# Per-tile MLP down projection, final layer norm and output store for the last batch

A Trainium2 kernel in raw Bass, reviewed for correctness before it was run.

## The reference

~~~python
import numpy as np
import jax
import jax.numpy as jnp
def _softmax(x, axis=-1):
    return jax.nn.softmax(x, axis=axis)
def _gelu(x):
    return jax.nn.gelu(x, approximate=True)
def _silu(x):
    return jax.nn.silu(x)
def _sigmoid(x):
    return jax.nn.sigmoid(x)
def _layernorm(x, axis=-1, eps=1e-05):
    m = jnp.mean(x, axis=axis, keepdims=True)
    v = jnp.var(x, axis=axis, keepdims=True)
    return (x - m) / jnp.sqrt(v + eps)
def _scatter_add(tgt, idx, src, axis=0):
    return tgt.at[idx].add(src)
def _segment_sum(src, seg, n):
    return jax.ops.segment_sum(src, seg, n)
kernel_name = 'mk_seq_postln_d1_jaxref_r8_8ce2a7'
def setup_inputs(seed: int=0):
    np.random.seed(seed)
    _w = jnp.asarray
    def _L0_attn_setup():
        import jax, jax.numpy as jnp
        import numpy as np
        H = 16
        def _split_heads(x, h):
            B, T, D = x.shape
            return x.reshape(B, T, h, D // h).transpose(0, 2, 1, 3)
        key = jax.random.key(seed)
        ks = jax.random.split(key, 7)
        B, T, D = (2, 256, 256)
        s = 0.02
        return {'x': jax.random.normal(ks[0], (B, T, D), dtype=jnp.float32), 'Wq1': jax.random.normal(ks[1], (D, D), dtype=jnp.float32) * s, 'Wq2': jax.random.normal(ks[2], (D, D), dtype=jnp.float32) * s, 'Wk': jax.random.normal(ks[3], (D, D), dtype=jnp.float32) * s, 'Wv': jax.random.normal(ks[4], (D, D), dtype=jnp.float32) * s, 'Wlam': jax.random.normal(ks[5], (D, H), dtype=jnp.float32) * s, 'Wo': jax.random.normal(ks[6], (D, D), dtype=jnp.float32) * s}
    _L0_attn_in = _L0_attn_setup()
    def _L0_ffn_setup():
        import jax, jax.numpy as jnp
        import numpy as np
        HIDDEN = 256
        INTER = 1024
        MOE_INTER = 128
        N_ROUTED = 8
        NUM_LOCAL = 8
        TOP_K = 2
        B, S = (4, 256)
        def _mlp(x, gw, uw, dw):
            g = x @ gw.T
            u = x @ uw.T
            return g * jax.nn.sigmoid(g) * u @ dw.T
        key = jax.random.key(seed)
        ks = jax.random.split(key, 8)
        std = 0.02
        return {'hidden_states': jax.random.normal(ks[0], (B, S, HIDDEN), jnp.float32), 'router_weight': jax.random.normal(ks[1], (N_ROUTED, HIDDEN), jnp.float32) * std, 'sh_gate': jax.random.normal(ks[2], (INTER, HIDDEN), jnp.float32) * std, 'sh_up': jax.random.normal(ks[3], (INTER, HIDDEN), jnp.float32) * std, 'sh_down': jax.random.normal(ks[4], (HIDDEN, INTER), jnp.float32) * std, 'r_gate': jax.random.normal(ks[5], (MOE_INTER, HIDDEN), jnp.float32) * std, 'r_up': jax.random.normal(ks[6], (MOE_INTER, HIDDEN), jnp.float32) * std, 'r_down': jax.random.normal(ks[7], (HIDDEN, MOE_INTER), jnp.float32) * std}
    _L0_ffn_in = _L0_ffn_setup()
    _d = {'L0_attn_x': _L0_attn_in['x'], 'L0_attn_Wq1': _L0_attn_in['Wq1'], 'L0_attn_Wq2': _L0_attn_in['Wq2'], 'L0_attn_Wk': _L0_attn_in['Wk'], 'L0_attn_Wv': _L0_attn_in['Wv'], 'L0_attn_Wlam': _L0_attn_in['Wlam'], 'L0_attn_Wo': _L0_attn_in['Wo'], 'L0_ffn_router_weight': _L0_ffn_in['router_weight'], 'L0_ffn_sh_gate': _L0_ffn_in['sh_gate'], 'L0_ffn_sh_up': _L0_ffn_in['sh_up'], 'L0_ffn_sh_down': _L0_ffn_in['sh_down'], 'L0_ffn_r_gate': _L0_ffn_in['r_gate'], 'L0_ffn_r_up': _L0_ffn_in['r_up'], 'L0_ffn_r_down': _L0_ffn_in['r_down']}
    _x0 = _d['L0_attn_x']
    _d['L0_attn_x'] = jax.random.normal(jax.random.fold_in(jax.random.key(seed), 1), (8, 256, 256), dtype=_x0.dtype)
    del _x0
    return _d
def reference(L0_attn_x, L0_attn_Wq1, L0_attn_Wq2, L0_attn_Wk, L0_attn_Wv, L0_attn_Wlam, L0_attn_Wo, L0_ffn_router_weight, L0_ffn_sh_gate, L0_ffn_sh_up, L0_ffn_sh_down, L0_ffn_r_gate, L0_ffn_r_up, L0_ffn_r_down):
    def _L0_attn_ref(x, Wq1, Wq2, Wk, Wv, Wlam, Wo):
        import jax, jax.numpy as jnp
        import numpy as np
        H = 16
        def _split_heads(x, h):
            B, T, D = x.shape
            return x.reshape(B, T, h, D // h).transpose(0, 2, 1, 3)
        B, T, D = x.shape
        d = D // H
        q1 = _split_heads(x @ Wq1, H)
        q2 = _split_heads(x @ Wq2, H)
        k = _split_heads(x @ Wk, H)
        v = _split_heads(x @ Wv, H)
        q = jnp.concatenate([q1, q2], axis=1)
        k2 = jnp.repeat(k, 2, axis=1)
        v2 = jnp.repeat(v, 2, axis=1)
        scale = 1.0 / jnp.sqrt(jnp.asarray(d, dtype=x.dtype))
        scores = jnp.einsum('bhqd,bhkd->bhqk', q, k2) * scale
        causal = jnp.tril(jnp.ones((T, T), dtype=bool))
        scores = jnp.where(causal, scores, jnp.finfo(scores.dtype).min)
        p = jax.nn.softmax(scores, axis=-1)
        y = jnp.einsum('bhqk,bhkd->bhqd', p, v2)
        y1, y2 = (y[:, :H], y[:, H:])
        lam = jax.nn.sigmoid(x @ Wlam).transpose(0, 2, 1)[..., None]
        y = y1 - lam * y2
        y = y.transpose(0, 2, 1, 3).reshape(B, T, D)
        return y @ Wo
    def _L0_ffn_ref(hidden_states, router_weight, sh_gate, sh_up, sh_down, r_gate, r_up, r_down):
        import jax, jax.numpy as jnp
        import numpy as np
        HIDDEN = 256
        INTER = 1024
        MOE_INTER = 128
        N_ROUTED = 8
        NUM_LOCAL = 8
        TOP_K = 2
        B, S = (4, 256)
        def _mlp(x, gw, uw, dw):
            g = x @ gw.T
            u = x @ uw.T
            return g * jax.nn.sigmoid(g) * u @ dw.T
        Bsz, Seq, H = hidden_states.shape
        x = hidden_states.reshape(-1, H)
        logits = x.astype(jnp.float32) @ router_weight.astype(jnp.float32).T
        topk_vals, topk_idx = jax.lax.top_k(logits, TOP_K)
        topk_w = jax.nn.softmax(topk_vals, axis=-1)
        slot_mask = (topk_idx < NUM_LOCAL).astype(topk_w.dtype)
        comb_w = jnp.sum(topk_w * slot_mask, axis=-1).astype(x.dtype)
        shared = _mlp(x, sh_gate, sh_up, sh_down)
        routed = _mlp(x, r_gate, r_up, r_down) * comb_w[:, None]
        return (shared + routed).reshape(Bsz, Seq, H)
    x = L0_attn_x
    x = _layernorm(x + _L0_attn_ref(x, L0_attn_Wq1, L0_attn_Wq2, L0_attn_Wk, L0_attn_Wv, L0_attn_Wlam, L0_attn_Wo), axis=-1)
    x = _layernorm(x + _L0_ffn_ref(x, L0_ffn_router_weight, L0_ffn_sh_gate, L0_ffn_sh_up, L0_ffn_sh_down, L0_ffn_r_gate, L0_ffn_r_up, L0_ffn_r_down), axis=-1)
    return x
_drawn_inputs = setup_inputs
def setup_inputs(seed=0):
    import zlib
    import numpy as np
    out = dict(_drawn_inputs(seed))
    spreads = {}
    factors = {'L0_attn_Wq1': 8.0,
     'L0_attn_Wq2': 8.0,
     'L0_attn_Wk': 8.0,
     'L0_attn_Wv': 3.24,
     'L0_attn_Wlam': 8.0,
     'L0_attn_Wo': 3.257,
     'L0_ffn_router_weight': 64.0,
     'L0_ffn_r_gate': 4.858,
     'L0_ffn_r_up': 4.773,
     'L0_ffn_r_down': 4.764,
     'L0_ffn_sh_gate': 3.593,
     'L0_ffn_sh_up': 3.556,
     'L0_ffn_sh_down': 3.549}
    for name, (base, spread) in spreads.items():
        noise = np.random.default_rng([zlib.crc32(name.encode()), seed]).standard_normal(out[name].shape)
        drawn = base * np.exp(spread * noise) if base else spread * noise
        out[name] = jnp.asarray(drawn.astype(out[name].dtype))
    for name, factor in factors.items():
        out[name] = (out[name] * factor).astype(out[name].dtype)
    return out
~~~

## The kernel before

This version passed the check below.

Parts that the change does not touch are left out, as marked.

~~~python
from contextlib import ExitStack
import concourse.bass as bass
from concourse import mybir
P = 128
B, T, D = 8, 256, 256
HEADS = 16
HEAD_DIM = D // HEADS
QHEADS = 2 * HEADS
INTER, MOE_INTER, ROUTED = 1024, 128, 8
TT = T // P
DK = D // P
FF_UNITS = (INTER + MOE_INTER) // P
SHARED_UNITS = INTER // P
QK_BLOCKS = 3 * D // P
Q_BLOCKS = 2 * D // P
QK_JOBS = QK_BLOCKS // 2
Q_JOBS = Q_BLOCKS // 2
BLOCK_HEADS = P // HEAD_DIM
PROJ_COLS = 4 * D + HEADS
Q_PARTS = (0, 0, 0, 1, 1, 2)
K_PARTS = (0, 1, 2, 0, 1, 0)
SLOTS = len(Q_PARTS)
K_RUNS = ((5, 1), (3, 2), (0, 3))
STACK_LOADS = SLOTS + len(K_RUNS)
STACK_ROWS = SLOTS * HEAD_DIM
MAX_PARTS = 2
GROUPS = 8
CONSTS = 6
ROUTER_STEPS = 5
NEWTON = 3
LN_STEPS = 2 * TT + 3 + (TT + 1) * NEWTON
NORM1_STEPS = LN_STEPS + 1
V_COLS = 32
RING = 3
STACKS = 2
X_SLOTS = 3
REST_SLOTS = 2
HALF = P // 2
Q_TILES = T // HALF
KEY_BLOCKS = D // P
S_TILE_HEADS = (8, 4, 2, 2)
S_JOBS = tuple((i, j) for i, heads in enumerate(S_TILE_HEADS) for j in range(HEADS // heads))
S_UNITS = len(S_JOBS)
T_UNITS = 3 * GROUPS
DOWN_CHUNKS = 4
QK_AT = (3, 6, 10)
X1T_AT, ROUTER_AT, LOGIT_AT = 11, 15, 19
SHARED_AT, ROUTED_AT = (1, 5, 8, 12), 18
FF_FIRST, FF_MAX, FF_Y0, FF_Y1 = 0, range(1, 4), 7, 8
FF_SCORES = {1: 4, 3: 5, 5: 6}
PROJ_CHUNKS = QK_JOBS + 1
W_PROJ = PROJ_CHUNKS
W_OUT = W_PROJ + 1
W_ROUTER = W_OUT + 1
SCALE = float(HEAD_DIM) ** -0.5
NEG = -3.0e38
EPS = 1e-5
RSQRT_SEED = float(0x5F3759DF - 0x400000)
# ... lines 59 to 62 left out
ALU = mybir.AluOpType
ACT = mybir.ActivationFunctionType
AX_X = mybir.AxisListType.X
def build_layer(nc, x, xT, w_proj, w_out, w_gu, w_down, w_router, out):
    with ExitStack() as ctx:
        def sb(name, shape, dt=F32):
            return ctx.enter_context(nc.sbuf_tensor(name, shape, dt))
        def sem(name):
            return ctx.enter_context(nc.semaphore(name))
        scratch = nc.dram_tensor("qk_parts_dram", [3, HEAD_DIM, BLOCK_HEADS, QK_JOBS, 2 * T], BF16, kind="Internal").ap()
# ... lines 73 to 109 left out
        comb = sb("comb", [P, 6, TT])
        mlp_out = sb("mlp_out", [P, 2 * TT, D])
        shared_out, routed_out = mlp_out[:, 0:TT, :], mlp_out[:, TT:2 * TT, :]
        prob_flat = prob[:, :, :, :].rearrange("p a b c -> p (a b c)")
        wp_raw = prob_flat[:, 0:DK * PROJ_COLS].rearrange("p (k n) -> p k n", k=DK)
        wo_raw, wr_raw = xz[1][:, :, :], xz[2][:, :, 0:P]
        gu_cols = 2 * FF_UNITS * P
        yv_cols = GROUPS * T
        GU_PIECES = ((1, slice(0, gu_cols), prob_flat[:, DK * PROJ_COLS:DK * PROJ_COLS + gu_cols]),
                     (0, slice(0, yv_cols), yv[:, :, :].rearrange("p g t -> p (g t)")),
                     (0, slice(yv_cols, gu_cols), mlp_out[:, RING, 0:gu_cols - yv_cols]))
        DOWN_PIECES = ((slice(0, RING), mlp_out[:, 0:RING, :]), (slice(RING, 2 * RING), gate_t[:, :, :]),
                       (slice(2 * RING, FF_UNITS), h_full[:, :, :]))
        W_GATE_UP = len(GU_PIECES)
        W_DOWN = W_GATE_UP + len(DOWN_PIECES)
        def proj_chunk(c):
            return slice(c * 2 * P, (c + 1) * 2 * P if c < QK_JOBS else PROJ_COLS)
        ring = [ctx.enter_context(nc.psum_tensor(f"ring{k}", [P, 512], F32)) for k in range(RING)]
        ybank = [ctx.enter_context(nc.psum_tensor(f"ybank{k}", [P, 512], F32)) for k in range(2)]
        misc = ctx.enter_context(nc.psum_tensor("misc", [P, 512], F32))
        ff = [ctx.enter_context(nc.psum_tensor(f"ff{k}", [P, 512], F32)) for k in range(2)]
        xt_loaded, x_loaded = sem("xt_loaded"), sem("x_loaded")
        wp_loaded = [sem(f"wp{c}_loaded") for c in range(PROJ_CHUNKS)]
        wo_loaded, wr_loaded = sem("wo_loaded"), sem("wr_loaded")
        wg_loaded = [sem(f"wg{n}_loaded") for n in range(len(GU_PIECES))]
        wd_loaded = [sem(f"wd{n}_loaded") for n in range(len(DOWN_PIECES))]
        parts_stored = [sem(f"parts{p}_stored") for p in range(3)]
        stack_loaded, max_loaded, out_stored = sem("stack_loaded"), sem("max_loaded"), sem("out_stored")
        consts_made, const_step = sem("consts_made"), sem("const_step")
        w_hi_done, w_lo_done = sem("w_hi_done"), sem("w_lo_done")
        mlp_w_hi_done, mlp_w_lo_done = sem("mlp_w_hi_done"), sem("mlp_w_lo_done")
        xt_hi_done, xt_lo_done = sem("xt_hi_done"), sem("xt_lo_done")
        qk_full, qk_raw_done, qk_h_done, qk_rest_done, qk_m_done, qk_l_done = (sem(n) for n in ("qk_full", "qk_raw_done", "qk_h_done", "qk_rest_done", "qk_m_done", "qk_l_done"))
        v_full, v_copied, v_done = sem("v_full"), sem("v_copied"), sem("v_done")
        s_full, max_done = sem("s_full"), sem("max_done")
        maxT_full, max_h_done, max_l_done = sem("maxT_full"), sem("max_h_done"), sem("max_l_done")
        t_full, exp_done, causal_done, pv_full, yv_done = (sem(n) for n in ("t_full", "exp_done", "causal_done", "pv_full", "yv_done"))
        y1_full, y2_full, y1_done, y2_done, y_done = (sem(n) for n in ("y1_full", "y2_full", "y1_done", "y2_done", "y_done"))
        yT_full, yT_hi_done, yT_lo_done, wo_full, z1_done = (sem(n) for n in ("yT_full", "yT_hi_done", "yT_lo_done", "wo_full", "z1_done"))
        x1_done, x1T_full, x1T_hi_done, x1T_lo_done = (sem(n) for n in ("x1_done", "x1T_full", "x1T_hi_done", "x1T_lo_done"))
        attn_step = sem("attn_step")
        gu_full, gate_th_done, gate_done, h_done, h_hi_done, h_lo_done = (sem(n) for n in ("gu_full", "gate_th_done", "gate_done", "h_done", "h_hi_done", "h_lo_done"))
        logitT_full, logitT_done, logit_full, top_done, top_exp_done = (sem(n) for n in ("logitT_full", "logitT_done", "logit_full", "top_done", "top_exp_done"))
        shared_full, routed_full, z2_shared_done, z2_done, out_done = (sem(n) for n in ("shared_full", "routed_full", "z2_shared_done", "z2_done", "out_done"))
        shared_copied, routed_copied = sem("shared_copied"), sem("routed_copied")
        router_step, norm2_step = sem("router_step"), sem("norm2_step")
        ATTN_STEPS = 1 + 3 * TT + NORM1_STEPS
        def is_first(b):
            return b == 0
        def rest_slot(b, n):
            return rest[:, (b * QK_JOBS + n) % REST_SLOTS, :]
        def s_job(u):
            i, j = S_JOBS[u]
            heads = S_TILE_HEADS[i]
            return i, range(j * heads, (j + 1) * heads), (i + 1) * HALF
        def spot(column):
            return divmod(column, Q_JOBS)
        def psum_order(ap):
            return ap.rearrange("p (h i t) -> p h i t", h=2, i=Q_TILES)
        def part_order(p, n):
            view = "p (i h t) -> p h i t" if n < Q_JOBS else "p (h i t) -> p h i t"
            return parts[:, p, n, :].rearrange(view, h=2, i=Q_TILES)
        def qk_bank(b, n):
            return (ybank[0], ybank[1], misc if is_first(b) else ybank[0])[n]
        block = ctx.enter_context(nc.Block())
        @block.sync
        def _(sp):
            def load_xt(b):
                if not is_first(b):
                    sp.wait_ge(xt_hi_done, b)
                    sp.wait_ge(xt_lo_done, b)
                sp.dma_start(xt_raw[:, :, :], xT[b].rearrange("(k p) t -> p k t", p=P)).then_inc(xt_loaded, 16)
            def store_part(b, n, p):
                sp.wait_ge((qk_h_done, qk_m_done, qk_l_done)[p], b * QK_JOBS + n + 1)
                sp.dma_start(scratch[p].rearrange("d r n t -> r d n t")[:, :, n, :], parts[:, p, n, :]).then_inc(parts_stored[p], 16)
            def store_parts(b, jobs):
                for n in jobs:
                    for p in range(3):
                        store_part(b, n, p)
            def load_stacks(b):
                if b >= STACKS:
                    sp.wait_ge(t_full, (b - STACKS + 1) * T_UNITS)
                for p in range(3):
                    sp.wait_ge(parts_stored[p], (b + 1) * (16 * QK_JOBS))
                    for s in range(SLOTS):
                        if Q_PARTS[s] == p:
                            sp.dma_start(q_stacks[b % STACKS][HEAD_DIM * s:HEAD_DIM * (s + 1), :, :, :], scratch[p, :, :, 0:Q_JOBS, :]).then_inc(stack_loaded, 16)
                    s, count = K_RUNS[p]
                    sp.dma_start(k_stacks[b % STACKS][HEAD_DIM * s:HEAD_DIM * (s + count), :, :, :],
                                 scratch[0:count, :, :, Q_JOBS, :].rearrange("p d r t -> (p d) r t")).then_inc(stack_loaded, 16)
            def load_max(b):
                for p, made in enumerate((max_h_done, max_l_done)):
                    sp.wait_ge(made, b + 1)
                    sp.dma_start(q_stacks[b % STACKS][STACK_ROWS + p:STACK_ROWS + p + 1, :, :, :], max_parts[:, p, :]).then_inc(max_loaded, 16)
            def load_x(b):
                if b >= X_SLOTS:
                    sp.wait_ge(out_stored, (b - X_SLOTS + 1) * 16)
                elif b > 0:
                    sp.wait_ge(w_lo_done, W_ROUTER)
                sp.dma_start(xz[b % X_SLOTS][:, :, :], x[b].rearrange("(t p) d -> p t d", p=P)).then_inc(x_loaded, 16)
            def store_out(b):
                sp.wait_ge(out_done, (b + 1) * TT)
                sp.dma_start(out[b].rearrange("(t p) d -> p t d", p=P), xz[b % X_SLOTS][:, :, :]).then_inc(out_stored, 16)
            def iteration(i, has_next=True, has_last=True):
                load_x(i)
                if has_next:
# ... lines 216 to 221 left out
                if is_first(i):
                    for n, (units, raw) in enumerate(DOWN_PIECES):
                        sp.dma_start(raw, w_down.rearrange("(n p) d -> p n d", p=P)[:, units, :]).then_inc(wd_loaded[n], 16)
                if has_last:
                    store_out(i - 2)
            load_xt(0)
            for c in range(PROJ_CHUNKS):
                cols = proj_chunk(c)
                sp.dma_start(wp_raw[:, :, cols], w_proj[:, cols].rearrange("(k p) n -> p k n", p=P)).then_inc(wp_loaded[c], 16)
            sp.dma_start(wo_raw, w_out.rearrange("(k p) n -> p k n", p=P)).then_inc(wo_loaded, 16)
            sp.wait_ge(consts_made, 1)
            sp.dma_start(wr_raw[:, :, 0:ROUTED], w_router.rearrange("(k p) n -> p k n", p=P)).then_inc(wr_loaded, 16)
            for n, (k, cols, raw) in enumerate(GU_PIECES):
                sp.dma_start(raw, w_gu[k * P:(k + 1) * P, cols]).then_inc(wg_loaded[n], 16)
            for n, p in ((0, 0), (1, 0), (0, 1), (2, 0), (1, 1), (2, 1), (0, 2), (1, 2), (2, 2)):
                store_part(0, n, p)
            load_xt(1)
            load_stacks(0)
            for i in range(B):
                iteration(i, has_next=i + 1 < B, has_last=i >= 2)
            store_out(B - 2)
            store_out(B - 1)
            sp.wait_ge(out_stored, 16 * B)
        @block.gpsimd
        def _(pool):
            pool.memset(xz[2][:, :, :], 0.0).then_inc(consts_made, 1)
            pool.wait_ge(consts_made, 1)
            for k_stack in k_stacks:
                pool.memset(k_stack[STACK_ROWS:STACK_ROWS + MAX_PARTS, :, :, :], 1.0).then_inc(const_step, 1)
            pool.wait_ge(const_step, STACKS)
            pool.memset(ident[:, :], 0.0).then_inc(const_step, 1)
            pool.memset(ident_b[:, :], 0.0).then_inc(const_step, 1)
            pool.memset(mask_b[:, :], 0.0).then_inc(const_step, 1)
            pool.memset(v_ones[:, :, :, HEAD_DIM:V_COLS], 0.0).then_inc(const_step, 1)
            pool.wait_ge(const_step, STACKS + 4)
            for m in (ident, ident_b):
                pool.affine_select(out=m[:, :], in_=m[:, :], compare_op=ALU.not_equal, fill=1.0, base=0,
                                   pattern=[[-1, P]], channel_multiplier=1).then_inc(consts_made, 1)
            for h in range(2):
                pool.wait_ge(consts_made, 3 + h)
                half = mask_b[h * HALF:(h + 1) * HALF, :]
                pool.affine_select(out=half, in_=half, compare_op=ALU.is_ge, fill=NEG, base=0,
                                   pattern=[[-1, HALF]], channel_multiplier=1).then_inc(consts_made, 1)
            pool.wait_ge(consts_made, CONSTS - 1)
            pool.memset(v_ones[:, :, :, HEAD_DIM:HEAD_DIM + 1], 1.0).then_inc(consts_made, 1)
            def split_xt(b):
                pool.wait_ge(xt_hi_done, b + 1)
                pool.tensor_tensor(xt_lo[:, :, :], xt_raw[:, :, :], xt_hi[:, :, :].bitcast(F32), ALU.subtract).then_inc(xt_lo_done, 1)
            def rest_part(b, n):
                pool.wait_ge(qk_raw_done, (b - 1) * QK_JOBS + n + 1)
                pool.wait_ge(qk_h_done, b * QK_JOBS + n + 1)
                raw = psum_order(rest_slot(b, n))
                pool.tensor_tensor(raw, raw, part_order(0, n), ALU.subtract).then_inc(qk_rest_done, 1)
            def third_part(b, n):
                if not is_first(b):
                    pool.wait_ge(parts_stored[2], b * (16 * QK_JOBS))
                pool.wait_ge(qk_m_done, b * QK_JOBS + n + 1)
                pool.tensor_tensor(part_order(2, n), psum_order(rest_slot(b, n)), part_order(1, n), ALU.subtract).then_inc(qk_l_done, 1)
            def split_weight(n, lo, raw, hi):
                pool.wait_ge(mlp_w_hi_done, n)
                pool.tensor_tensor(lo, raw, hi.bitcast(F32), ALU.subtract).then_inc(mlp_w_lo_done, 1)
            def h_rests(b, units):
                for n in units:
                    pool.wait_ge(h_hi_done, b * FF_UNITS + n + 1)
                    pool.tensor_tensor(h_lo[:, n, :], h_full[:, n % RING, :], h_hi[:, n, :].bitcast(F32),
                                       ALU.subtract).then_inc(h_lo_done, 1)
            def causal(b, groups):
                for g in groups:
                    first = prob[:, g % RING, 0:2, 0:T].rearrange("p x (i c) -> p x i c", i=2)
                    last = prob[:, g % RING, 2, :].rearrange("p (x i c) -> p x i c", x=2, i=2)
                    for units, v in ((2, first), (3, last)):
                        pool.wait_ge(exp_done, b * T_UNITS + 3 * g + units)
                        pool.affine_select(out=v, in_=v, compare_op=ALU.is_ge, fill=0.0, base=0,
                                           pattern=[[0, 2], [HALF, 2], [0, 2], [1, HALF]], channel_multiplier=-1).then_inc(causal_done, 1)
            def add_shared(b):
                z = xz[b % X_SLOTS]
                pool.wait_ge(shared_copied, b + 1)
                pool.tensor_tensor(z[:, :, :], z[:, :, :], shared_out, ALU.add).then_inc(z2_shared_done, 1)
            def add_routed(b):
                z = xz[b % X_SLOTS]
                pool.wait_ge(routed_copied, (b + 1) * TT)
                pool.wait_ge(z2_shared_done, b + 1)
                pool.tensor_tensor(z[:, :, :], z[:, :, :], routed_out, ALU.add).then_inc(z2_done, TT)
            def iteration(i, has_next, has_prev, has_last):
                if has_next:
# ... lines 307 to 334 left out
        def _(act):
# ... lines 336 to 354 left out
            def values(b, t):
                act.wait_ge(v_full, b * TT + t + 1)
                copy(v_ones[:, t, :, 0:HEAD_DIM], ring[1 + t][:, 0:D].rearrange("p (h d) -> p h d", h=HEADS)).then_inc(v_copied, 1)
                act.activation(lam_th[:, t, :], ring[1 + t][:, D:D + HEADS], ACT.Tanh, scale=0.5).then_inc(v_done, 1)
            def max_first(b):
                act.wait_ge(maxT_full, b + 1)
# ... lines 361 to 363 left out
            def exps(b, g, units=range(3)):
                for u in units:
                    act.wait_ge(t_full, b * T_UNITS + 3 * g + u + 1)
                    if u == 0 and g >= RING:
                        act.wait_ge(pv_full, b * GROUPS + g - RING + 1)
                    act.activation(prob[:, g % RING, u, :], ring[u][:, :], ACT.Exp, scale=SCALE).then_inc(exp_done, 1)
            def gate_tanh(b, n):
                act.wait_ge(gu_full, b * FF_UNITS + n + 1)
                if is_first(b) and n == 0:
                    act.wait_ge(mlp_w_lo_done, W_DOWN)
                if n >= RING:
                    act.wait_ge(h_done, b * FF_UNITS + n - RING + 1)
                act.activation(gate_t[:, n % RING, :], ff[n % 2][:, 0:T], ACT.Tanh, scale=0.5).then_inc(gate_th_done, 1)
            def h_first(b, n):
                act.wait_ge(h_done, b * FF_UNITS + n + 1)
                copy(h_hi[:, n, :], h_full[:, n % RING, :]).then_inc(h_hi_done, 1)
            def mlp_units(b, units):
# ... lines 381 to 387 left out
            def first_norm(b):
                act.wait_ge(attn_step, (b + 1) * ATTN_STEPS)
                z = xz[b % X_SLOTS]
                for t in range(TT):
                    act.activation(z[:, t, :], z[:, t, :], ACT.Identity, bias=ln_shift[:, t:t + 1],
                                   scale=ln_t[:, 0, 1, t:t + 1]).then_inc(x1_done, 1)
            def x1T_first(b):
                act.wait_ge(x1T_full, b + 1)
# ... lines 396 to 399 left out
            def router_exp(b):
                act.wait_ge(router_step, b * ROUTER_STEPS + 1)
                act.activation(comb[:, 1, :], comb[:, 0, :], ACT.Exp).then_inc(top_exp_done, 1)
            def copy_shared(b):
                act.wait_ge(shared_full, b + 1)
# ... lines 405 to 407 left out
            def scale_routed(b):
                act.wait_ge(routed_full, b + 1)
                act.wait_ge(router_step, (b + 1) * ROUTER_STEPS)
                if not is_first(b):
                    act.wait_ge(z2_done, b * TT)
                for t in range(TT):
                    act.activation(routed_out[:, t, :], ff[0][:, t * D:(t + 1) * D], ACT.Copy,
                                   scale=comb[:, 5, t:t + 1]).then_inc(routed_copied, 1)
            def iteration(i, has_next, has_prev, has_last):
                if has_next:
# ... lines 418 to 500 left out
        def _(pe):
# ... lines 502 to 634 left out
            def x1T_job(b):
# ... lines 636 to 640 left out
                mm.then_inc(x1T_full, 1)
            def gu_units(b, units, router_first=True):
                for n in units:
                    if n == 0:
# ... lines 645 to 655 left out
                    if n > 1:
                        pe.wait_ge(h_done, b * FF_UNITS + n - 1)
                    if is_first(b) and n == 0:
                        pe.wait_ge(mlp_w_lo_done, W_GATE_UP)
# ... lines 660 to 665 left out
            def router_job(b, bank=ff[0]):
                pe.wait_ge(x1T_hi_done, b + 1)
                pe.wait_ge(x1T_lo_done, b + 1)
                if not is_first(b):
                    pe.wait_ge(h_done, b * FF_UNITS)
                else:
                    pe.wait_ge(w_hi_done, W_ROUTER)
# ... lines 673 to 676 left out
            def logit_job(b, bank=ff[1]):
# ... lines 678 to 682 left out
                mm.then_inc(logit_full, 1)
            def down(bank, t, units, first, last):
                for n in units:
                    q = slice(t * P, (t + 1) * P)
                    mm = product(bank[:, t * D:(t + 1) * D], h_hi[:, n, q], h_lo[:, n, q], wd_hi[:, n, :], wd_lo[:, n, :],
                                 n == first, n == last)
                return mm
            def shared_chunk(b, c, bank=ff[1]):
                half = SHARED_UNITS * TT // DOWN_CHUNKS
                t, n = divmod(c * half, SHARED_UNITS)
                if t == 0:
                    pe.wait_ge(h_lo_done, b * FF_UNITS + n + half)
                mm = down(bank, t, range(n, n + half), 0, SHARED_UNITS - 1)
                if c == DOWN_CHUNKS - 1:
                    mm.then_inc(shared_full, 1)
            def routed_job(b, bank=ff[0]):
                if bank is ff[0]:
                    pe.wait_ge(logitT_done, b + 2)
                pe.wait_ge(h_lo_done, (b + 1) * FF_UNITS)
                for t in range(TT):
                    mm = down(bank, t, range(SHARED_UNITS, FF_UNITS), SHARED_UNITS, FF_UNITS - 1)
# ... lines 704 to 744 left out
                if has_next:
                    v_job(i + 1, 1)
                wo_job(i)
            for n in range(QK_JOBS):
                qk_job(0, n)
            pe.wait_ge(w_hi_done, W_PROJ)
            pe.wait_ge(w_lo_done, W_PROJ)
            for t in range(TT):
                v_job(0, t)
            pe.wait_ge(consts_made, CONSTS)
            for i in range(B):
                iteration(i, i + 1 < B, i >= 1, i >= 2)
            for c in range(DOWN_CHUNKS - 1):
                shared_chunk(B - 2, c)
            routed_job(B - 2, ring[1])
            x1T_job(B - 1)
            shared_chunk(B - 2, DOWN_CHUNKS - 1)
            router_job(B - 1, ybank[1])
            gu_units(B - 1, range(0, 1), router_first=False)
            logit_job(B - 1, ybank[0])
            gu_units(B - 1, range(1, FF_UNITS), router_first=False)
            for c in range(DOWN_CHUNKS):
                shared_chunk(B - 1, c, ring[0])
            routed_job(B - 1, ring[2])
        @block.vector
        def _(dve):
            def stepper(semaphore, done):
                count = [done]
                def step(ins):
                    count[0] = count[0] + 1
                    ins.then_inc(semaphore, 1)
                def settle():
                    dve.wait_ge(semaphore, count[0])
                return step, settle
            def norm_stats(which, z, step, settle):
                for t in range(TT):
                    step(dve.bn_stats(ln_stats[:, which, t, :], z[:, t, :]))
            def norm_mean(which, step, settle):
                settle()
                for t in range(TT):
                    step(dve.bn_aggr(ln_mv[:, which, t, :], ln_stats[:, which, t, :]))
            def norm_half(which, step, settle):
                settle()
                step(dve.tensor_scalar(ln_t[:, which, 0, :], ln_mv[:, which, :, 1], EPS, 0.5, ALU.add, ALU.mult))
            def norm_seed(which, step, settle):
# ... lines 790 to 793 left out
                step(dve.tensor_scalar(ln_t[:, which, 1, :].bitcast(I32), seed, -1.0, RSQRT_SEED, ALU.mult, ALU.add))
            def norm_newton(which, step, settle):
                half_var, r, a = ln_t[:, which, 0, :], ln_t[:, which, 1, :], ln_t[:, which, 2, :]
                settle()
# ... lines 798 to 813 left out
            def split_xt(b):
                dve.wait_ge(xt_hi_done, b + 1)
                dve.tensor_tensor(xt_lo[:, :, :], xt_raw[:, :, :], xt_hi[:, :, :].bitcast(F32), ALU.subtract).then_inc(xt_lo_done, 1)
            def qk_rest(b, n):
                dve.wait_ge(qk_h_done, b * QK_JOBS + n + 1)
                if n >= REST_SLOTS:
                    dve.wait_ge(qk_l_done, n + 1 - REST_SLOTS)
                dve.tensor_tensor(psum_order(rest_slot(b, n)), psum_order(qk_bank(b, n)[:, :]), part_order(0, n), ALU.subtract).then_inc(qk_rest_done, 1)
            def row_max(b, u):
                dve.wait_ge(s_full, b * S_UNITS + u + 1)
                i, columns, keys = s_job(u)
                dve.tensor_reduce(neg_max[:, columns.start:columns.stop, i], ring[u % RING][:, 0:len(columns) * keys].rearrange("p (h k) -> p h k", k=keys),
                                  AX_X, ALU.max,
                                  negate=True).then_inc(max_done, 1)
            def max_second(b):
                dve.wait_ge(max_h_done, b + 1)
                dve.tensor_tensor(max_parts[:, 1, :], misc[0:HEADS * Q_TILES, 0:P], max_parts[:, 0, :], ALU.subtract).then_inc(max_l_done, 1)
            def mlp_unit(b, n):
                dve.wait_ge(gate_th_done, b * FF_UNITS + n + 1)
                dve.scalar_tensor_tensor(gate_t[:, n % RING, :], gate_t[:, n % RING, :], 1.0, ff[n % 2][:, 0:T], ALU.add,
                                         ALU.mult).then_inc(gate_done, 1)
                dve.wait_ge(gate_done, b * FF_UNITS + n + 1)
                if n >= RING:
                    dve.wait_ge(h_lo_done, b * FF_UNITS + n - RING + 1)
                dve.scalar_tensor_tensor(h_full[:, n % RING, :], gate_t[:, n % RING, :], 0.5, ff[n % 2][:, T:2 * T], ALU.mult,
                                         ALU.mult).then_inc(h_done, 1)
            def evacuate_pv(b, g):
                dve.wait_ge(pv_full, b * GROUPS + g + 1)
                dve.tensor_copy(yv[:, g, :], ybank[g % 2][:, 0:T]).then_inc(yv_done, 1)
            def normalize_y(b, t, step, settle):
                def heads(bank):
# ... lines 845 to 854 left out
                dve.tensor_tensor(y1[:, t, :].rearrange(view, h=HEADS), heads(ybank[0])[:, :, 0:HEAD_DIM], wide(recip[:, 0, :]),
                                  ALU.mult).then_inc(y1_done, 1)
                settle()
                dve.wait_ge(y_done, b * TT + t)
                dve.tensor_tensor(y2[:, :].rearrange(view, h=HEADS), heads(ybank[1])[:, :, 0:HEAD_DIM], wide(recip[:, 2, :]),
                                  ALU.mult).then_inc(y2_done, 1)
                dve.wait_ge(y1_done, b * TT + t + 1)
                dve.wait_ge(y2_done, b * TT + t + 1)
                dve.tensor_tensor(y1[:, t, :], y1[:, t, :], y2[:, :], ALU.subtract).then_inc(y_done, 1)
            def yT_second(b):
                dve.wait_ge(yT_hi_done, b + 1)
                dve.tensor_tensor(yT_lo[:, :, :], misc[:, :].rearrange("p (k t) -> p k t", k=DK), yT_hi[:, :, :].bitcast(F32),
                                  ALU.subtract).then_inc(yT_lo_done, 1)
            def add_input(b):
                dve.wait_ge(wo_full, b + 1)
                dve.wait_ge(x_loaded, (b + 1) * 16)
                z = xz[b % X_SLOTS]
                dve.tensor_tensor(z[:, :, :], ybank[0][:, :].rearrange("p (t d) -> p t d", t=TT), z[:, :, :], ALU.add).then_inc(z1_done, 1)
                dve.wait_ge(z1_done, b + 1)
            def x1T_second(b):
                dve.wait_ge(x1T_hi_done, b + 1)
                dve.tensor_tensor(x1T_lo[:, :, :], misc[:, :].rearrange("p (k t) -> p k t", k=DK), x1T_hi[:, :, :].bitcast(F32),
                                  ALU.subtract).then_inc(x1T_lo_done, 1)
            def router_top(b, step, bank=ff[1]):
                dve.wait_ge(logit_full, b + 1)
# ... lines 880 to 883 left out
            def router_sum(b, step, settle):
# ... lines 885 to 891 left out
                step(dve.tensor_tensor(comb[:, 5, :], comb[:, 3, :], comb[:, 4, :], ALU.add))
            def add_shared(b, bank=ff[1]):
                z = xz[b % X_SLOTS]
                dve.wait_ge(shared_full, b + 1)
                dve.tensor_tensor(z[:, :, :], bank[:, :].rearrange("p (t d) -> p t d", t=TT), z[:, :, :], ALU.add).then_inc(z2_shared_done, 1)
            def add_routed(b, bank=ff[0]):
                z = xz[b % X_SLOTS]
                dve.wait_ge(routed_full, b + 1)
                dve.wait_ge(z2_shared_done, b + 1)
                dve.wait_ge(router_step, (b + 1) * ROUTER_STEPS)
                for t in range(TT):
                    dve.scalar_tensor_tensor(z[:, t, :], bank[:, t * D:(t + 1) * D], comb[:, 5, t:t + 1], z[:, t, :], ALU.mult,
                                             ALU.add).then_inc(z2_done, 1)
            def second_norm_start(b, step, settle):
                dve.wait_ge(z2_done, (b + 1) * TT)
                norm_stats(1, xz[b % X_SLOTS], step, settle)
                norm_mean(1, step, settle)
                norm_half(1, step, settle)
                norm_seed(1, step, settle)
            def second_norm_end(b, step, settle):
                settle()
                z = xz[b % X_SLOTS]
                for t in range(TT):
                    dve.tensor_scalar(z[:, t, :], z[:, t, :], ln_mv[:, 1, t, 0:1], ln_t[:, 1, 1, t:t + 1], ALU.subtract,
                                      ALU.mult).then_inc(out_done, 1)
            def iteration(i, has_prev, has_last):
                attn = stepper(attn_step, i * ATTN_STEPS)
                router_steps = stepper(router_step, (i - 1) * ROUTER_STEPS)
                norm2 = stepper(norm2_step, (i - 2) * LN_STEPS)
                if has_prev:
                    before = stepper(attn_step, i * ATTN_STEPS - NORM1_STEPS + TT)
                for u in range(S_UNITS):
                    row_max(i, u)
                    if has_prev:
                        if u < NEWTON + 4:
                            first_norm_step(u, *before)
                        if u - 2 == X1T_AT:
                            x1T_second(i - 1)
                        if u - 1 == LOGIT_AT:
                            router_top(i - 1, router_steps[0])
                if has_prev:
                    mlp_unit(i - 1, FF_FIRST)
                max_second(i)
                attn[0](dve.tensor_scalar(lam[:, :, :], lam_th[:, :, :], 0.5, 0.5, ALU.mult, ALU.add))
                if has_prev:
                    for n in FF_MAX:
                        mlp_unit(i - 1, n)
# ... lines 939 to 962 left out
            def split_weight(n, lo, raw, hi):
                dve.wait_ge(w_hi_done, n)
                dve.tensor_tensor(lo, raw, hi.bitcast(F32), ALU.subtract).then_inc(w_lo_done, 1)
            def split_mlp_weight(n, lo, raw, hi):
                dve.wait_ge(mlp_w_hi_done, n)
                dve.tensor_tensor(lo, raw, hi.bitcast(F32), ALU.subtract).then_inc(mlp_w_lo_done, 1)
            split_xt(0)
            for c in range(QK_JOBS):
# ... lines 971 to 979 left out
            for i in range(B):
                iteration(i, i >= 1, i >= 2)
            first = stepper(attn_step, B * ATTN_STEPS - NORM1_STEPS + TT)
            for n in range(NEWTON + 4):
                first_norm_step(n, *first)
            x1T_second(B - 1)
            add_shared(B - 2)
            add_routed(B - 2, ring[1])
            last_router = stepper(router_step, (B - 1) * ROUTER_STEPS)
            router_top(B - 1, last_router[0], ybank[0])
            norm2 = stepper(norm2_step, (B - 2) * LN_STEPS)
            for n in range(FF_UNITS):
                mlp_unit(B - 1, n)
                if n == 0:
                    router_sum(B - 1, *last_router)
                if n == 1:
                    second_norm_start(B - 2, *norm2)
                if 1 < n < NEWTON + 2:
                    norm_newton(1, *norm2)
                if n == NEWTON + 2:
                    second_norm_end(B - 2, *norm2)
            add_shared(B - 1, ring[0])
            add_routed(B - 1, ring[2])
            norm2 = stepper(norm2_step, (B - 1) * LN_STEPS)
            second_norm_start(B - 1, *norm2)
            for _ in range(NEWTON):
                norm_newton(1, *norm2)
            second_norm_end(B - 1, *norm2)
_OUT = ((B, T, D), "float32")
def kernel(**inputs):
    import numpy as np
    import concourse.bacc as bacc
    from concourse.bass_utils import run_bass_kernel_spmd
    a = {n[len("L0_"):]: np.asarray(v) for n, v in inputs.items()}
    gate = np.concatenate([a["ffn_sh_gate"], a["ffn_r_gate"]]).reshape(FF_UNITS, 1, P, D)
    up = np.concatenate([a["ffn_sh_up"], a["ffn_r_up"]]).reshape(FF_UNITS, 1, P, D)
    q_cols = np.concatenate([a["attn_Wq1"], a["attn_Wq2"]], axis=1).reshape(D, Q_JOBS, BLOCK_HEADS, 2, HEAD_DIM)
    q_cols = q_cols.transpose(0, 1, 3, 2, 4).reshape(D, 2 * D)
    arrays = {
        "x": a["attn_x"],
        "xT": a["attn_x"].transpose(0, 2, 1),
        "w_proj": np.concatenate([q_cols, a["attn_Wk"], a["attn_Wv"], a["attn_Wlam"]], axis=1),
        "w_out": a["attn_Wo"],
        "w_gu": np.concatenate([gate, up], axis=1).reshape(2 * FF_UNITS * P, D).T,
        "w_down": np.concatenate([a["ffn_sh_down"], a["ffn_r_down"]], axis=1).T,
        "w_router": a["ffn_router_weight"].T,
    }
    arrays = {n: np.ascontiguousarray(v) for n, v in arrays.items()}
    nc = bacc.Bacc("TRN2", target_bir_lowering=False, num_devices=1, dynamic_dma_scratch_size=1024)
    args = {n: nc.dram_tensor(n, v.shape, mybir.dt.from_np(v.dtype), kind="ExternalInput").ap() for n, v in arrays.items()}
    out = nc.dram_tensor("out", _OUT[0], F32, kind="ExternalOutput").ap()
# ... lines 1031 to 1033 left out
~~~

## The change

The tail of the kernel finishes the last batch one 128-token tile at a time instead of as a whole. For each tile TensorE computes the shared and routed down products into banks of that tile's own. VectorE then adds them to the residual and normalizes the tile, and the sync queue stores it. Work on tile 0 therefore overlaps TensorE's work on tile 1, and the first half of the output leaves earlier.

~~~diff
--- before.py
+++ after.py
@@ -127,8 +127,9 @@
         ring = [ctx.enter_context(nc.psum_tensor(f"ring{k}", [P, 512], F32)) for k in range(RING)]
         ybank = [ctx.enter_context(nc.psum_tensor(f"ybank{k}", [P, 512], F32)) for k in range(2)]
         misc = ctx.enter_context(nc.psum_tensor("misc", [P, 512], F32))
         ff = [ctx.enter_context(nc.psum_tensor(f"ff{k}", [P, 512], F32)) for k in range(2)]
+        last_shared, last_routed = (ring[0], ring[1]), (ring[2], ybank[1])
         xt_loaded, x_loaded = sem("xt_loaded"), sem("x_loaded")
         wp_loaded = [sem(f"wp{c}_loaded") for c in range(PROJ_CHUNKS)]
         wo_loaded, wr_loaded = sem("wo_loaded"), sem("wr_loaded")
         wg_loaded = [sem(f"wg{n}_loaded") for n in range(len(GU_PIECES))]
@@ -151,8 +152,9 @@
         gu_full, gate_th_done, gate_done, h_done, h_hi_done, h_lo_done = (sem(n) for n in ("gu_full", "gate_th_done", "gate_done", "h_done", "h_hi_done", "h_lo_done"))
         logitT_full, logitT_done, logit_full, top_done, top_exp_done = (sem(n) for n in ("logitT_full", "logitT_done", "logit_full", "top_done", "top_exp_done"))
         shared_full, routed_full, z2_shared_done, z2_done, out_done = (sem(n) for n in ("shared_full", "routed_full", "z2_shared_done", "z2_done", "out_done"))
         shared_copied, routed_copied = sem("shared_copied"), sem("routed_copied")
+        last_shared_full, last_routed_full, last_shared_added, last_norm_step = (sem(n) for n in ("last_shared_full", "last_routed_full", "last_shared_added", "last_norm_step"))
         router_step, norm2_step = sem("router_step"), sem("norm2_step")
         ATTN_STEPS = 1 + 3 * TT + NORM1_STEPS
         def is_first(b):
             return b == 0
@@ -239,10 +241,12 @@
             load_stacks(0)
             for i in range(B):
                 iteration(i, has_next=i + 1 < B, has_last=i >= 2)
             store_out(B - 2)
-            store_out(B - 1)
-            sp.wait_ge(out_stored, 16 * B)
+            for t in range(TT):
+                sp.wait_ge(out_done, (B - 1) * TT + t + 1)
+                sp.dma_start(out[B - 1, t * P:(t + 1) * P, :], xz[(B - 1) % X_SLOTS][:, t, :]).then_inc(out_stored, 16)
+            sp.wait_ge(out_stored, 16 * (B - 1 + TT))
         @block.gpsimd
         def _(pool):
             pool.memset(xz[2][:, :, :], 0.0).then_inc(consts_made, 1)
             pool.wait_ge(consts_made, 1)
@@ -762,11 +766,13 @@
             router_job(B - 1, ybank[1])
             gu_units(B - 1, range(0, 1), router_first=False)
             logit_job(B - 1, ybank[0])
             gu_units(B - 1, range(1, FF_UNITS), router_first=False)
-            for c in range(DOWN_CHUNKS):
-                shared_chunk(B - 1, c, ring[0])
-            routed_job(B - 1, ring[2])
+            for t in range(TT):
+                pe.wait_ge(h_lo_done, (B - 1) * FF_UNITS + SHARED_UNITS)
+                down(last_shared[t], t, range(SHARED_UNITS), 0, SHARED_UNITS - 1).then_inc(last_shared_full, 1)
+                pe.wait_ge(h_lo_done, B * FF_UNITS)
+                down(last_routed[t], t, range(SHARED_UNITS, FF_UNITS), SHARED_UNITS, FF_UNITS - 1).then_inc(last_routed_full, 1)
         @block.vector
         def _(dve):
             def stepper(semaphore, done):
                 count = [done]
@@ -913,8 +919,35 @@
                 z = xz[b % X_SLOTS]
                 for t in range(TT):
                     dve.tensor_scalar(z[:, t, :], z[:, t, :], ln_mv[:, 1, t, 0:1], ln_t[:, 1, 1, t:t + 1], ALU.subtract,
                                       ALU.mult).then_inc(out_done, 1)
+            def last_tile(t, step, settle):
+                z = xz[(B - 1) % X_SLOTS][:, t, :]
+                one = slice(t, t + 1)
+                half_var, r, a = ln_t[:, 1, 0, one], ln_t[:, 1, 1, one], ln_t[:, 1, 2, one]
+                dve.wait_ge(last_shared_full, t + 1)
+                dve.tensor_tensor(z, last_shared[t][:, t * D:(t + 1) * D], z, ALU.add).then_inc(last_shared_added, 1)
+                dve.wait_ge(last_routed_full, t + 1)
+                dve.wait_ge(last_shared_added, t + 1)
+                dve.wait_ge(router_step, B * ROUTER_STEPS)
+                step(dve.scalar_tensor_tensor(z, last_routed[t][:, t * D:(t + 1) * D], comb[:, 5, one], z, ALU.mult, ALU.add))
+                settle()
+                step(dve.bn_stats(ln_stats[:, 1, t, :], z))
+                settle()
+                step(dve.bn_aggr(ln_mv[:, 1, t, :], ln_stats[:, 1, t, :]))
+                settle()
+                step(dve.tensor_scalar(half_var, ln_mv[:, 1, t, 1:2], EPS, 0.5, ALU.add, ALU.mult))
+                settle()
+                step(dve.tensor_scalar(ln_i[:, 1, one], half_var.bitcast(I32), 1, None, ALU.logical_shift_right))
+                settle()
+                step(dve.tensor_scalar(r.bitcast(I32), ln_i[:, 1, one], -1.0, RSQRT_SEED, ALU.mult, ALU.add))
+                for _ in range(NEWTON):
+                    settle()
+                    step(dve.scalar_tensor_tensor(a, r, r, half_var, ALU.mult, ALU.mult))
+                    settle()
+                    step(dve.scalar_tensor_tensor(r, a, 1.5, r, ALU.subtract, ALU.mult, reverse0=True))
+                settle()
+                dve.tensor_scalar(z, z, ln_mv[:, 1, t, 0:1], r, ALU.subtract, ALU.mult).then_inc(out_done, 1)
             def iteration(i, has_prev, has_last):
                 attn = stepper(attn_step, i * ATTN_STEPS)
                 router_steps = stepper(router_step, (i - 1) * ROUTER_STEPS)
                 norm2 = stepper(norm2_step, (i - 2) * LN_STEPS)
@@ -997,15 +1030,11 @@
                 if 1 < n < NEWTON + 2:
                     norm_newton(1, *norm2)
                 if n == NEWTON + 2:
                     second_norm_end(B - 2, *norm2)
-            add_shared(B - 1, ring[0])
-            add_routed(B - 1, ring[2])
-            norm2 = stepper(norm2_step, (B - 1) * LN_STEPS)
-            second_norm_start(B - 1, *norm2)
-            for _ in range(NEWTON):
-                norm_newton(1, *norm2)
-            second_norm_end(B - 1, *norm2)
+            last_step, last_settle = stepper(last_norm_step, 0)
+            for t in range(TT):
+                last_tile(t, last_step, last_settle)
 _OUT = ((B, T, D), "float32")
 def kernel(**inputs):
     import numpy as np
     import concourse.bacc as bacc
~~~

## The check

The check is the build for the chip, then a run in the instruction-level simulator with its race detector on. The run must end, and the outputs must be finite and agree with the reference within bounds. The ways it can end:

A. it passes
B. a data race: two accesses to the same memory (SBUF, PSUM or DRAM) that nothing orders, a PSUM bank conflict among them
C. a semaphore race: a wait that different increments can meet, or an increment or clear that is not ordered with a wait and can change what the wait sees
D. deadlock or hang: instructions wait on each other for ever, whether the build finds the cycle, the simulator stops, or the run times out
E. NaN or inf turns up in an output or on the way
F. wrong values: finite, but they differ from the reference by more than the check allows
G. a read of memory that was never written or still holds another tile's data, or an access out of bounds
H. the build refuses the kernel: no space, an operand or instruction that the hardware rules do not allow, or a check of the builder such as low-precision accumulation
I. the chip stops the program with an error

## The review, before the run

**PSUM banks.** `last_shared, last_routed = (ring[0], ring[1]), (ring[2], ybank[1])` gives the four products four different banks. While VectorE reads `ring[0]` and `ring[2]` for tile 0, TensorE writes only `ring[1]` and `ybank[1]`. No bank has both engines in it. `ring[0]` and `ring[2]` served the same batch before, behind the same kind of `h_lo_done` wait. The two new reuses need proof.

- `ring[1]` still holds the routed product of batch 6, which VectorE reads in `add_routed(B - 2, ring[1])`.
  - Those reads increment `z2_done`. At `n == 1`, `second_norm_start(B - 2, ...)` waits for `z2_done` at 14, which is 12 from Pool for batches 0 to 5 plus 2 from VectorE.
  - `mlp_unit(B - 1, 2)` and later units come after that wait. Their `h_done` leads through ScalarE's `h_hi_done` and Pool's `h_lo_done` to TensorE's wait for `(B - 1) * FF_UNITS + SHARED_UNITS` = 71.
  - The overwrite is ordered after the read.
- `ybank[1]` holds the transposed logits from `router_job(B - 1, ybank[1])`.
  - `logit_job(B - 1, ybank[0])` consumes their SBUF copy, so it must wait for `logitT_done`, and it precedes the new loop on TensorE.
  - `router_top` reads `ybank[0]`, which is not reused.
  - The body of `logit_job` is not shown, so this is the place that deserves the least trust.

**Accumulation.** `down` starts at `n == first` and ends at `n == last`. Each group has its bank to itself. Tile `t` writes columns `t * D:(t + 1) * D`, and VectorE reads the same slice, so no unwritten column is read.

**Operands.** Unit 7 is covered by `h_lo_done` at 71 and unit 8 by `B * FF_UNITS` = 72. On tile 1 both waits are already met. TensorE never waits for VectorE inside the loop, and VectorE finishes all its `mlp_unit` calls before `last_tile`, so no cycle forms.

**Residual tile.** The old code relied on `shared_full` to order the `z` update after ScalarE's `first_norm` and TensorE's transposes. `last_shared_full` comes from the same TensorE stream after `x1T_job(B - 1)`, so the order holds.

**New semaphores.**
- `last_shared_full` and `last_routed_full` go to 1 and 2, and are waited at `t + 1`.
- `last_shared_added` goes to 1 and 2. It protects the read of `z` in the routed add.
- `last_norm_step` takes 6 + 2·3 = 12 steps per tile. One stepper serves both tiles, so the second continues from 12 to 24. Only VectorE increments it.
- Dropped increments of `shared_full`, `routed_full`, `z2_shared_done` and `z2_done` for batch 7 lose only waits that were removed with them. ScalarE's copies and Pool's whole-batch adds stop at batch 5.
- About 86 semaphores are in use, under the 256 on the core, of which some are reserved.

**Normalization.** Every dependent step has `settle()` before it: add, `bn_stats`, `bn_aggr`, half variance, shift, seed, three Newton pairs and the final scale. Slices `one` are `[P, 1]`, legal as pointer scalars and as operands. The Newton form `(1.5 - half_var*r*r)*r` is right for a halved variance. Tiles use separate columns of `ln_t`, `ln_i`, `ln_mv` and `ln_stats`. Batch 6's reads of these columns end with `second_norm_end`, earlier in VectorE order, as in the old code, and the `gate_done` waits of the later `mlp_unit` calls cover them. `comb[:, 5, one]` is covered by `router_step` at 40.

**Store.** Batches 0 to 6 bring `out_done` to 14. The new waits are for 15 and 16. Row `t * P + p` matches the old rearrange. `out_stored` ends at 16·7 + 32 = 144 = `16 * (B - 1 + TT)`, and nothing waits for an intermediate value while these stores are in flight. The store of tile 0 and the VectorE writes of tile 1 touch disjoint bytes of `xz[1]`.

**Numerics.** The products and the order of additions match the old code.

Chances: A 91%, B 3%, C 1%, D 1%, E 0.5%, F 1.5%, G 0.5%, H 1%, I 0.5%.

Forecast: A

## The result

The version passed the check.

## An earlier try

An earlier version of this change failed with a data race:

~~~text
PsumBankConflict: PSUM bank conflict (core 0): DVE READ(ring0) and the earlier PE WRITE(ring0) both use PSUM bank 0, partitions 0-31, and nothing orders them: the earlier instruction is PE instruction #3485 and engine DVE is only synchronized with PE instructions through #3466. Two engines may not access one 2048-byte PSUM bank within the same 32-partition quadrant at the same time, reads included and whether or not their bytes overlap (here partitions 0-127 on PE and 0-127 on DVE): the bank is one single-ported RAM per partition and the hardware does not arbitrate. On trn2 the NEFF runs to completion and NRT reports TRAINIUM_NC_ERROR_TYPE_PSUM_COLLISION (NRT_EXEC_COMPLETED_WITH_ERR, code 1004), a colliding read can return corrupted data and a colliding Activation or DVE write is mostly dropped; measured for every pairing of a PE write, an Activation read or write and a DVE read or write in one block, clean across quadrants and across banks. Order the two with a semaphore wait, or put them on different banks. (neuron-cc's scheduler fences such pairs, in a pass concourse does not run; Tile serializes the accesses to each PSUM bank.)
[cut]
~~~

From that version to this one:

~~~diff
--- before.py
+++ after.py
@@ -122,18 +122,19 @@
                        (slice(2 * RING, FF_UNITS), h_full[:, :, :]))
         W_GATE_UP = len(GU_PIECES)
         W_DOWN = W_GATE_UP + len(DOWN_PIECES)
         def proj_chunk(c):
             return slice(c * 2 * P, (c + 1) * 2 * P if c < QK_JOBS else PROJ_COLS)
         ring = [ctx.enter_context(nc.psum_tensor(f"ring{k}", [P, 512], F32)) for k in range(RING)]
         ybank = [ctx.enter_context(nc.psum_tensor(f"ybank{k}", [P, 512], F32)) for k in range(2)]
         misc = ctx.enter_context(nc.psum_tensor("misc", [P, 512], F32))
         ff = [ctx.enter_context(nc.psum_tensor(f"ff{k}", [P, 512], F32)) for k in range(2)]
+        last_shared, last_routed = (ring[0], ring[1]), (ring[2], ybank[1])
         xt_loaded, x_loaded = sem("xt_loaded"), sem("x_loaded")
         wp_loaded = [sem(f"wp{c}_loaded") for c in range(PROJ_CHUNKS)]
         wo_loaded, wr_loaded = sem("wo_loaded"), sem("wr_loaded")
         wg_loaded = [sem(f"wg{n}_loaded") for n in range(len(GU_PIECES))]
         wd_loaded = [sem(f"wd{n}_loaded") for n in range(len(DOWN_PIECES))]
         parts_stored = [sem(f"parts{p}_stored") for p in range(3)]
         stack_loaded, max_loaded, out_stored = sem("stack_loaded"), sem("max_loaded"), sem("out_stored")
         consts_made, const_step = sem("consts_made"), sem("const_step")
         w_hi_done, w_lo_done = sem("w_hi_done"), sem("w_lo_done")
@@ -762,21 +763,21 @@
             routed_job(B - 2, ring[1])
             x1T_job(B - 1)
             shared_chunk(B - 2, DOWN_CHUNKS - 1)
             router_job(B - 1, ybank[1])
             gu_units(B - 1, range(0, 1), router_first=False)
             logit_job(B - 1, ybank[0])
             gu_units(B - 1, range(1, FF_UNITS), router_first=False)
             for t in range(TT):
                 pe.wait_ge(h_lo_done, (B - 1) * FF_UNITS + SHARED_UNITS)
-                down(ring[0], t, range(SHARED_UNITS), 0, SHARED_UNITS - 1).then_inc(last_shared_full, 1)
+                down(last_shared[t], t, range(SHARED_UNITS), 0, SHARED_UNITS - 1).then_inc(last_shared_full, 1)
                 pe.wait_ge(h_lo_done, B * FF_UNITS)
-                down(ring[2], t, range(SHARED_UNITS, FF_UNITS), SHARED_UNITS, FF_UNITS - 1).then_inc(last_routed_full, 1)
+                down(last_routed[t], t, range(SHARED_UNITS, FF_UNITS), SHARED_UNITS, FF_UNITS - 1).then_inc(last_routed_full, 1)
         @block.vector
         def _(dve):
             def stepper(semaphore, done):
                 count = [done]
                 def step(ins):
                     count[0] = count[0] + 1
                     ins.then_inc(semaphore, 1)
                 def settle():
                     dve.wait_ge(semaphore, count[0])
@@ -918,23 +919,23 @@
                 z = xz[b % X_SLOTS]
                 for t in range(TT):
                     dve.tensor_scalar(z[:, t, :], z[:, t, :], ln_mv[:, 1, t, 0:1], ln_t[:, 1, 1, t:t + 1], ALU.subtract,
                                       ALU.mult).then_inc(out_done, 1)
             def last_tile(t, step, settle):
                 z = xz[(B - 1) % X_SLOTS][:, t, :]
                 one = slice(t, t + 1)
                 half_var, r, a = ln_t[:, 1, 0, one], ln_t[:, 1, 1, one], ln_t[:, 1, 2, one]
                 dve.wait_ge(last_shared_full, t + 1)
-                dve.tensor_tensor(z, ring[0][:, t * D:(t + 1) * D], z, ALU.add).then_inc(last_shared_added, 1)
+                dve.tensor_tensor(z, last_shared[t][:, t * D:(t + 1) * D], z, ALU.add).then_inc(last_shared_added, 1)
                 dve.wait_ge(last_routed_full, t + 1)
                 dve.wait_ge(last_shared_added, t + 1)
                 dve.wait_ge(router_step, B * ROUTER_STEPS)
-                step(dve.scalar_tensor_tensor(z, ring[2][:, t * D:(t + 1) * D], comb[:, 5, one], z, ALU.mult, ALU.add))
+                step(dve.scalar_tensor_tensor(z, last_routed[t][:, t * D:(t + 1) * D], comb[:, 5, one], z, ALU.mult, ALU.add))
                 settle()
                 step(dve.bn_stats(ln_stats[:, 1, t, :], z))
                 settle()
                 step(dve.bn_aggr(ln_mv[:, 1, t, :], ln_stats[:, 1, t, :]))
                 settle()
                 step(dve.tensor_scalar(half_var, ln_mv[:, 1, t, 1:2], EPS, 0.5, ALU.add, ALU.mult))
                 settle()
                 step(dve.tensor_scalar(ln_i[:, 1, one], half_var.bitcast(I32), 1, None, ALU.logical_shift_right))
                 settle()
~~~

## Which parts matter

Each of these was run through the same check:

- the change without its part at lines 243 to 244 (from `store_out(B - 1)`) of the kernel before: passed the check
- the change without its part at lines 766 to 768 (from `for c in range(DOWN_CHUNKS):`) of the kernel before: deadlocked ("DeadlockException: Deadlock detected! / simulate(): machine quiescent with 6 timeline(s) still parked — deadlock: /   core 0 I-395: parked on SemWait { wait: SyncWait { sync_type: semaphore, id: 177, ant_name: Some("out_done"), wait_mode: sem_ge_imm, wait_value: Some(15), wait_reg: None }, receive_overhead_ns: 0 }")

## Why

The four products of the tail each have a PSUM bank to themselves. The line is `last_shared, last_routed = (ring[0], ring[1]), (ring[2], ybank[1])`. For tile 0 VectorE reads `ring[0]` and `ring[2]`, and TensorE then moves on to tile 1 and writes `ring[1]` and `ybank[1]`.

That separation is needed because nothing makes TensorE wait for VectorE's reads of tile 0. Its waits in the loop are on `h_lo_done`, at `(B - 1) * FF_UNITS + SHARED_UNITS` = 71 and `B * FF_UNITS` = 72. Both are already met when tile 1 starts.

The earlier try settles this. It differed only in using `ring[0]` for both shared products and `ring[2]` for both routed ones, and it failed with `PsumBankConflict` on `ring0`. The tiles used disjoint columns, `t * D:(t + 1) * D`, and that did not help: the message says the rule holds "whether or not their bytes overlap".

The code names the pair. The tile 1 read waits for `last_shared_full` at 2, after every write to the bank. The tile 0 read waits only for 1, which leaves tile 1's writes unordered with it. Whether `ring[2]` alone would also have been reported was not run.

The two banks added for tile 1 carry earlier data, so their reuse must be ordered too.

- `ring[1]` held batch 6's routed product, read by `add_routed(B - 2, ring[1])`. Those reads raise `z2_done`, and `second_norm_start(B - 2, *norm2)` waits for 14 at `n == 1`. The later `mlp_unit` calls lead through `h_done`, `h_hi_done` and `h_lo_done` to TensorE's wait for 71.
- `ybank[1]` held the output of `router_job(B - 1, ybank[1])`. `logit_job` comes before the loop on TensorE and uses that result. Its waits are not printed, but the race detector accepted the reuse.

The counts close. `last_shared_full` and `last_routed_full` each reach 2 and are waited for at `t + 1`. One stepper serves both tiles, with 12 steps each, so `last_norm_step` ends at 24. A new stepper starting at 0 for tile 1 would have made its waits pass early (not run).

The run without the TensorE part shows that the new semaphores need their producer. In that version TensorE runs the old chunks and raises only `shared_full` and `routed_full`. VectorE, after its last `mlp_unit`, reaches `dve.wait_ge(last_shared_full, t + 1)` with t = 0, and no instruction raises that semaphore.

The sync engine, after `store_out(B - 2)`, waits for the first tile's `out_done`, which VectorE raises only at the end of `last_tile`. The printed entry is this wait, `out_done` at 15, one above the 14 that batches 0 to 6 leave.

The run without the new stores passed. The old `store_out(B - 1)` waits for `out_done` at 16, and the two tiles still raise it twice. Splitting the store is therefore not needed for correctness. With the split, `out_stored` ends at 16·(7 + 2) = 144, which matches the last wait.

The evidence does not show whether the tail became faster. It also does not test each ordering chain above by removing it.

## On a chip

No chip run is shown. The page "PSUM — Partial Sum Buffer" of the Trainium skill says a bank collision on trn2 ends the run with error status 1004 and that a colliding read mostly returns wrong data, so this version relies on the bank ordering that the race detector accepted. Whether the early first store and the overlap save time is left open, and nothing shown measures it.

## The review in hindsight

The forecast was right. The deciding step was the first paragraph: "While VectorE reads `ring[0]` and `ring[2]` for tile 0, TensorE writes only `ring[1]` and `ybank[1]`." The earlier try fails where tile 1 brings TensorE back into `ring[0]`, which VectorE reads for tile 0.

The review then traced the old contents of `ring[1]` through `z2_done` at 14 and the `h_lo_done` chain, and it named `ybank[1]` as the place to trust least. Its counts for `out_done`, 14 and then 15 and 16, agree with the wait value in the deadlock message.

Three statements are loose. The sentence quoted above leaves out that TensorE may still be writing `ring[2]` for tile 0 while VectorE reads `ring[0]`; those are different banks. "Every dependent step has `settle()` before it: add" is not so for the routed add, which is guarded by `dve.wait_ge(last_shared_added, t + 1)`. "TensorE never waits for VectorE inside the loop" holds for direct waits only, because `h_lo_done` depends on VectorE's `h_done`. None of them affects the conclusion.

## What to carry to other kernels

When a whole-batch step is split into tiles so that a producer and a consumer overlap, give each tile in flight its own PSUM bank or add a wait back to the producer. Disjoint columns of one bank are not enough, as the earlier try showed. For each bank newly brought in, trace the last reader of its old contents to the new writer. When semaphores are renamed for the tail, check that producer and consumer change together, since leaving the producer on the old names deadlocked here.
